# A change to a kernel

A Trainium2 kernel in raw Bass for eight cores. Each change is traced through the code before it is run; then its result is given, and at the end why.

## The inputs

From the reference program:

~~~python
kernel_name = 'mk_dlrm_tower_d1_rec_r8_d5b4e5'
~~~

The reference program's inputs, by name, type and shape, before any split over the cores:

~~~text
dense_ctx: float32 [2048, 16]
ids: int32 [2048, 32]
tbl_0: float32 [1000, 32]
tbl_1: float32 [1000, 32]
tbl_2: float32 [1000, 32]
tbl_3: float32 [125000, 32]
tbl_4: float32 [1000, 32]
tbl_5: float32 [125000, 32]
tbl_6: float32 [1000, 32]
tbl_7: float32 [12500, 32]
tbl_8: float32 [1000, 32]
tbl_9: float32 [125000, 32]
tbl_10: float32 [12500, 32]
tbl_11: float32 [12500, 32]
tbl_12: float32 [125000, 32]
tbl_13: float32 [1000, 32]
tbl_14: float32 [12500, 32]
tbl_15: float32 [125000, 32]
tbl_16: float32 [125000, 32]
tbl_17: float32 [12500, 32]
tbl_18: float32 [1250, 32]
tbl_19: float32 [125000, 32]
tbl_20: float32 [1250, 32]
tbl_21: float32 [12500, 32]
tbl_22: float32 [12500, 32]
tbl_23: float32 [1000, 32]
tbl_24: float32 [1250, 32]
tbl_25: float32 [1250, 32]
tbl_26: float32 [1000, 32]
tbl_27: float32 [1250, 32]
tbl_28: float32 [1000, 32]
tbl_29: float32 [1000, 32]
tbl_30: float32 [1250, 32]
tbl_31: float32 [1000, 32]
W_top1: float32 [145, 512]
b_top1: float32 [512]
W_top2: float32 [512, 256]
b_top2: float32 [256]
W_top3: float32 [256, 1]
L0_rec_W0: float32 [128, 1024]
L0_rec_b0: float32 [128]
L0_rec_W1: float32 [128, 2048]
L0_rec_b1: float32 [128]
L0_rec_W2: float32 [1, 2048]
L0_rec_b2: float32 [1]
~~~

## The kernel

This version passes the check below. Parts that the changes do not touch are left out, as marked.

~~~python
import numpy as np
import concourse.bass as bass
from concourse import mybir
from contextlib import ExitStack
F32 = mybir.dt.float32
F32R = mybir.dt.float32r
I32 = mybir.dt.int32
ALU = mybir.AluOpType
ACT = mybir.ActivationFunctionType
AX = mybir.AxisListType
CORES = 8
B, F, D = 2048 // CORES, 32, 32
O = 128
H = O // 2
DENSE, HID1, HID2 = 16, 512, 256
T = 512
SB = T // D
NQ = B // SB
QUAD = 4
NK = NQ // QUAD
REP = 128 // F
ROT_PAIRS = F // REP // 2
GATHERS = SB * F // 128
SHIFT_S, SHIFT_HALF = 4, F // 2
SHIFT0 = [t % 4 + SHIFT_HALF * (t // 4) for t in range(2 * ROT_PAIRS)]
ROT = 2 * ROT_PAIRS
W0_TILES, W1_TILES, W2_TILES = 4, 16, QUAD
W1_SPLIT = W1_TILES // 2 + 2
AHEAD = 2
PICKED = [None, 0, 1, ROT // 2, 2, 3]
PICKS = len(PICKED)
W = GATHERS * D
LAYER1 = [("L1", u, half, 0) for u in range(ROT_PAIRS) for half in range(2)]
STREAM = LAYER1[0:4] + [("L0", 0, 0, 2)] + LAYER1[4:6] + [("L0", 1, 0, 2)] + LAYER1[6:8]
FIRST_STREAMS = {0: LAYER1[0:6] + [("L0", 0, 0, 1), ("L0", 1, 0, 1)] + LAYER1[6:8],
                 1: (LAYER1[0:2] + [("L0", 0, 0, 1), ("L0", 1, 0, 1)] + LAYER1[2:6] + [("L0", 0, 0, 2)] + LAYER1[6:8]
                     + [("L0", 1, 0, 2)])}
def forms_of(entry):
    kind, u, half, _ = entry
    return "split" if kind == "L1" and half == 1 and u >= 1 else "whole"
P_RING, PART_RING = 8, 4
X_RING, XG_RING, XQ_RING, XREP_RING, DIRECT_RING = 3, 4, 3, 2, 3
LOW_BACK = 2
AT_Z0, AT_Z1 = 3, 6
AT_H1LO, AT_DIRECT = 7, 7
AT_V, AT_LAST_V = 7, 6
LAST_Z2_BY_ACT, LAST_Z2_BY_DVE = (0, 1), (2, 3)
AT_X_MAIN = {(0, 7): 1, (1, 4): 2, (1, 11): 3, **{(q, 9): q + AHEAD for q in range(2, NQ - AHEAD)}}
FIRST_Z0 = {0: 8, 1: 5}
Z2_PRODUCT, Z2_SUM, Z2_OUT = (1, 3), (1, 5), (1, 6)
WARM_UP, WARM_KEEP = 9, 1
W1_PARTS, W2_PARTS = (0, 1), (0, 7)
TOP_LOAD_STEP = 2
XS_AT = {0: [3], 1: [6], 3: [8], 4: [9], 5: [10, 11], 6: [12], 7: [13], 8: [14], 9: [15]}
XS_LATE = {0: [4, 5], 1: [7]}
XQ_AT = {1: [0, 1, 2, 3, 4, 5], 2: [6, 7], 4: [8], 5: [9], 6: [10, 11], 7: [12], 8: [13], 9: [14], 10: [15]}
def gather_after(q, g):
    if q < QUAD:
        return None if q < 3 else 1 + g // 2
    n = (q - QUAD) * GATHERS + g
    return 2 + 7 * n // 8 if q < 2 * QUAD else 20 + 2 * (n - QUAD * GATHERS)
LAST_DENSE = (NQ - 1, 6)
TO_HID1, TO_HID2, TO_Y = [(13, 9), (14, 1), (14, 2), (14, 3)], (15, 3), (15, 5)
HID1_OUT, HID2_OUT, Y_OUT = {(14, 3): (0, 1), (14, 7): (2, 3)}, (15, 6), (15, 7)
MLP_BLOCKS = [(0, 3 * QUAD * SB), (3 * QUAD * SB, B)]
class Slot:
    def __init__(self, entry, step, at):
        self.kind, self.u, self.half, ahead = entry
        self.split = forms_of(entry) == "split"
        self.step, self.at = step, at
        self.q = step + ahead
def all_slots():
    slots = [Slot(e, -1, u) for u, e in enumerate([("L0", 0, 0, 1), ("L0", 1, 0, 1)])]
    for q in range(NQ):
        stream = FIRST_STREAMS.get(q, STREAM if q + AHEAD < NQ else LAYER1)
        slots += [Slot(e, q, at) for at, e in enumerate(stream)]
    part = 0
    for n, x in enumerate(slots):
        x.n = n + 1
        part += x.split
        x.part = part
    return slots
SLOTS = all_slots()
STEPS = {q: [x for x in SLOTS if x.step == q] for q in range(-1, NQ)}
PARTS = [x for x in SLOTS if x.split]
FIRST_L1 = next(x.n for x in SLOTS if x.kind == "L1")
def slot_of(kind, q, u, half=0):
    return next(x for x in SLOTS if (x.kind, x.q, x.u, x.half) == (kind, q, u, half))
def last_of(kind, q):
    return [x for x in SLOTS if (x.kind, x.q) == (kind, q)][-1]
def windows(xs, q, first, rows):
    return bass.AP(tensor=xs.tensor, offset=xs.offset + (2 * F * q + first) * T,
                   ap=[[T, F], [SHIFT_S * T, REP], [1, rows * T]])
def scratch_rows(xs, q, n):
    return bass.AP(tensor=xs.tensor, offset=xs.offset + 2 * F * q * T + GATHERS * D * n,
                   ap=[[T, F], [F * T, 2], [1, GATHERS * D]])
def px_unit(q):
    return q if q < QUAD else QUAD - 1 + q // QUAD
def last_chunk(unit):
    return unit if unit < QUAD else QUAD * (unit - QUAD + 2) - 1
PX_AT = {(0, 6): 1, (1, 2): 2, (1, 9): 3, **{(QUAD * k - AHEAD, 8): QUAD - 1 + k for k in range(1, NK)}}
def build(nc, table, ids, dense_ctx, w0_d, w0x_d, w1_d, w2_d, bias_d, ones_d, pick_d,
          W_top1, b_top1, W_top2, b_top2, W_top3, out):
    ctx = ExitStack()
    with ctx:
        def sb(name, shape, dt=F32):
            return ctx.enter_context(nc.sbuf_tensor(name, shape, dt))
        def ps(name, shape):
            return ctx.enter_context(nc.psum_tensor(name, shape, F32))
        def sem(name):
            return ctx.enter_context(nc.semaphore(name))
        xs = nc.dram_tensor("x_scratch", (NQ, 2 * F, T), F32).ap()
        ids_t = sb("ids_t", [128, NQ * GATHERS + 1], I32)
        idx, base = ids_t[:, 0:NQ * GATHERS], ids_t[:, NQ * GATHERS:NQ * GATHERS + 1]
        XG = sb("XG", [128, XG_RING, GATHERS * D])
# ... lines 116 to 118 left out
        hT_rows = sb("hT_rows", [128, T])
        hT = hT_rows[0:H, :]
        hrep = sb("hrep", [128, 2, 2, T])
        P = sb("P", [128, P_RING, 2, T])
        Phi, Plo = sb("Phi", [128, PART_RING, 2, T], F32R), sb("Plo", [128, PART_RING, 2, T], F32R)
        PX = sb("PX", [128, T])
# ... lines 125 to 128 left out
        Qp = sb("Qp", [128, T])
        ones = sb("ones", [128, QUAD])
        z2m = sb("z2m", [128, NK, QUAD, SB // REP, REP])
        feat = sb("feat", [128, B])
        w0x = sb("w0x", [128, 2, 4, 128])
        w0x_sum, w0x_low = sb("w0x_sum", [128, 4, 128]), sb("w0x_low", [128, 2, 128])
        W0xhi, W0xmix = sb("W0xhi", [128, 4, 128], F32R), sb("W0xmix", [128, 2, 128], F32R)
# ... lines 136 to 138 left out
        W2hi, W2lo = sb("W2hi", [128, W2_TILES, 128], F32R), sb("W2lo", [128, W2_TILES, 128], F32R)
        bias = sb("bias", [128, 3])
        b0t, b1t, b2t = (bias[:, n:n + 1] for n in range(3))
        W2f = sb("W2f", [H, 128])
        wt1, wtz = sb("wt1", [128, HID1]), sb("wtz", [128, HID1])
        wtd, denseT = hT_rows[H:H + DENSE, 0:HID1], h1f_rows[H:H + DENSE, 0:B]
        wt2, wt3 = sb("wt2", [128, HID1 // 128, HID2]), sb("wt3", [128, HID2 // 128, 1])
        bt1, bt2 = sb("bt1", [128, HID1 // 128]), sb("bt2", [128, HID2 // 128])
        hid1, hid2 = sb("hid1", [128, HID1 // 128, B]), sb("hid2", [128, HID2 // 128, B])
        y = xrep[0:1, 0, 0:B]
        w0a, w0b = (hid1[:, 2 * n:2 * n + 2, :].rearrange("p k n -> p (k n)").rearrange("p (t n) -> p t n", n=128)
                    for n in range(2))
        w2 = hid2[:, :, :].rearrange("p k n -> p (k n)").rearrange("p (t n) -> p t n", n=128)
        pick = P[:, P_RING - 1, :, :].rearrange("p t n -> p (t n)").rearrange("p (k n) -> p k n", n=128)
        pz0, picked_banks = ps("pz0", [128, 2, T]), ps("picked_banks", [128, 6, T])
        pz1, pV, pM = (picked_banks[:, 2 * n:2 * n + 2, :] for n in range(3))
        def by_blocks(a):
            return a.rearrange("p (n c) -> p n c", n=REP)
        def piece(k, n):
            if k < QUAD:
                return picked_banks[:, n, W * k:W * k + W]
            return picked_banks[:, QUAD + n // 2, 2 * W * (n % 2) + W * (k - QUAD):2 * W * (n % 2) + W * (k - QUAD) + W]
        second_banks = picked_banks[:, QUAD:6, :].rearrange("p b (n t c) -> p (b n) t c", n=2, c=W)
        def picked(k):
            return picked_banks[:, 0:REP, W * k:W * k + W] if k < QUAD else second_banks[:, :, k - QUAD, :]
        picked_pair = picked_banks[:, 0:REP, W:3 * W].rearrange("p n (t c) -> p t n c", c=W)
        def copy_of(k):
            return by_blocks(xrep[:, 0, :] if k == 0 else xrot[:, 0, PICKED[k], :])
        idx_loaded, idx_ready = sem("idx_loaded"), sem("idx_ready")
        w0_loaded, w0x_loaded, w2_loaded, bias_loaded = (sem("w0_loaded"), sem("w0x_loaded"), sem("w2_loaded"),
                                                         sem("bias_loaded"))
        top_loaded, w1f_loaded = sem("top_loaded"), sem("w1f_loaded")
        w2f_loaded, pick_loaded = sem("w2f_loaded"), sem("pick_loaded")
        pick_done, pick_first, copied = sem("pick_done"), sem("pick_first"), sem("copied")
        h_spread, warm_zero = sem("h_spread"), sem("warm_zero")
        w0_sum, w_hi, w_low_rows, w_lo, z2m_zero = (sem("w0_sum"), sem("w_hi"), sem("w_low_rows"), sem("w_lo"),
                                                    sem("z2m_zero"))
        xg_gathered = [sem(f"xg_gathered{r}") for r in range(XG_RING)]
        xs_written = [sem(f"xs_written{r}") for r in range(XG_RING)]
        xq_loaded = [sem(f"xq_loaded{r}") for r in range(XQ_RING)]
        xqrot_loaded = sem("xqrot_loaded")
        xrep_loaded = [sem(f"xrep_loaded{r}") for r in range(XREP_RING)]
        early_loaded = [sem(f"early_loaded{r}") for r in range(X_RING)]
        across_loaded = {q: sem(f"across_loaded{q}") for q in (1, 2)}
        late_loaded = [sem(f"late_loaded{r}") for r in range(X_RING)]
        h_made = sem("h_made")
        h_loaded = [sem(f"h_loaded{r}") for r in range(2)]
        made = sem("made")
        hi_ready, lo_ready, main_done = sem("hi_ready"), sem("lo_ready"), sem("main_done")
        px_made, pxhi_ready, pxlo_ready = sem("px_made"), sem("pxhi_ready"), sem("pxlo_ready")
        z0_done, z0_read, z1_read = sem("z0_done"), sem("z0_read"), sem("z1_read")
        h1_ready, h1lo_ready, direct_used = sem("h1_ready"), sem("h1lo_ready"), sem("direct_used")
        v_done, q_done, ones_loaded = sem("v_done"), sem("q_done"), sem("ones_loaded")
        z2_sum, z2_ready = sem("z2_sum"), sem("z2_ready")
        hid1_done, hid1_act = sem("hid1_done"), sem("hid1_act")
        hid2_done, hid2_act = sem("hid2_done"), sem("hid2_act")
        y_done, y_copied, stored = sem("y_done"), sem("y_copied"), sem("stored")
        TOP_LOADS = 8
        def gathered(q):
            return xg_gathered[q % XG_RING], 16 * GATHERS * (q // XG_RING + 1)
        def written(q):
            return xs_written[q % XG_RING], 16 * REP * (q // XG_RING + 1)
        def write_scratch(engine, q, parts):
            engine.wait_ge(*gathered(q))
            for n in parts:
                engine.dma_start(scratch_rows(xs, q, n), XG[F * n:F * n + F, q % XG_RING, :].unsqueeze(1)
                                 .broadcast_to([F, 2, GATHERS * D])).then_inc(xs_written[q % XG_RING], 16)
        def turn(q, ring):
            return 16 * (q // ring + 1)
        def turn_past_first(q, ring):
            return 16 * ((q + ring - 1) // ring)
        def z2_of(rows, k):
            return pV[rows, k % 2, 0:SB // REP * QUAD].rearrange("p (n c) -> p c n", c=QUAD)
        def hid1_psum(blk, m):
            first, end = MLP_BLOCKS[blk]
            n = end - first
            if blk == 0:
                return pM[:, m // 2, n * (m % 2):n * (m % 2) + n]
            return pM[:, m, 0:n] if m < 2 else pz0[:, m % 2, 0:n]
        def hid2_psum(blk, m):
            first, end = MLP_BLOCKS[blk]
            return (pz1 if blk else pM)[:, m, 0:end - first]
        block = ctx.enter_context(nc.Block())
        @block.sync
        def _(sp):
            def load_xrep(q):
                if q >= XREP_RING:
                    sp.wait_ge(made, last_of("L0", q - XREP_RING).n)
                    if q - XREP_RING < QUAD:
                        sp.wait_ge(px_made, q - XREP_RING + 1)
                sp.wait_ge(*written(q))
                sp.dma_start(xrep[:, q % XREP_RING, :], xs[q, 0:F, :].unsqueeze(1).broadcast_to([F, REP, T])
                             ).then_inc(xrep_loaded[q % XREP_RING], 16)
            def load_early(q):
                if q >= X_RING:
                    sp.wait_ge(made, slot_of("L1", q - X_RING, 1, 1).n)
                sp.wait_ge(*written(q))
                sp.dma_start(xrot[:, q % X_RING, 0:ROT // 2, :].rearrange("p r t -> p (r t)"),
                             windows(xs, q, SHIFT0[0], ROT // 2)).then_inc(early_loaded[q % X_RING], 16)
            def load_across(q):
                sp.wait_ge(*written(q))
                sp.dma_start(xrot[:, q % X_RING, ROT // 2, :], windows(xs, q, SHIFT0[ROT // 2], 1)).then_inc(across_loaded[q], 16)
            def load_late(q):
                if q >= X_RING:
                    sp.wait_ge(made, last_of("L1", q - X_RING).n)
                    if q - X_RING < QUAD:
                        sp.wait_ge(px_made, q - X_RING + 1)
                sp.wait_ge(*written(q))
                first = ROT // 2 + (q < X_RING)
                sp.dma_start(xrot[:, q % X_RING, first:ROT, :].rearrange("p r t -> p (r t)"),
                             windows(xs, q, SHIFT0[first], ROT - first)).then_inc(late_loaded[q % X_RING], 16)
            def load_xq(q):
                k, c = divmod(q, QUAD)
                rows = slice(F * c, F * c + F)
                if k >= XQ_RING:
                    sp.wait_ge(q_done, k - XQ_RING + 1)
                sp.wait_ge(*written(q))
                sp.dma_start(XQ[rows, k % XQ_RING, :], xs[q, 0:F, :]).then_inc(xq_loaded[k % XQ_RING], 16)
                if k >= 1:
                    if k >= 2:
                        sp.wait_ge(px_made, QUAD + k - 1)
                    sp.dma_start(XQrot[rows, :], xs[q, F // 2:F // 2 + F, :]).then_inc(xqrot_loaded, 16)
            def load_top(n):
                to, of = [(wt1[:, :], W_top1[0:128, :]),
                          (wtz[:, :], W_top1[128:129, :].broadcast_to([128, HID1])),
                          (wtd, W_top1[129:129 + DENSE, :]),
                          (denseT, dense_ctx),
                          (wt2[:, :, :], W_top2.rearrange("(k p) n -> p k n", p=128)),
                          (wt3[:, :, :], W_top3.rearrange("(k p) n -> p k n", p=128)),
                          (bt1[:, :], b_top1.rearrange("(m p) -> p m", p=128)),
                          (bt2[:, :], b_top2.rearrange("(m p) -> p m", p=128))][n]
                sp.dma_start(to, of, allow_slow_non_contiguous=True).then_inc(top_loaded, 16)
            sp.dma_start(ids_t[:, :], ids).then_inc(idx_loaded, 16)
            sp.wait_ge(idx_loaded, 16)
            sp.dma_start(P[:, P_RING - 1, :, :].rearrange("p t n -> p (t n)"), pick_d).then_inc(pick_loaded, 16)
            write_scratch(sp, 0, range(REP))
            sp.dma_start(W1f[:, :, :], w1_d).then_inc(w1f_loaded, 16)
            load_late(0)
            write_scratch(sp, 1, range(REP))
            load_xrep(1)
            load_early(1)
            load_across(1)
            write_scratch(sp, 2, range(REP))
            load_xrep(2)
# ... lines 283 to 300 left out
            for blk, (first, end) in enumerate(MLP_BLOCKS):
                sp.wait_ge(y_copied, blk + 1)
                sp.dma_start(out[first:end, :].rearrange("n o -> o n"), y[:, first:end]).then_inc(stored, 16)
            sp.wait_ge(stored, 16 * len(MLP_BLOCKS))
        @block.gpsimd
        def _(pool):
            def gather(q, g):
                if q == 1 and g == 0:
                    pool.wait_ge(pick_done, 3)
                if q >= XG_RING and g == 0:
                    pool.wait_ge(*written(q - XG_RING))
                after = gather_after(q, g)
                if after is not None:
                    pool.wait_ge(made, after)
                n = q * GATHERS + g
                nc.gpsimd.indirect_dma_start(XG[:, q % XG_RING, D * g:D * g + D], None, table,
                                             bass.IndirectOffsetOnAxis(ap=idx[:, n:n + 1], axis=0)
                                             ).then_inc(xg_gathered[q % XG_RING], 16)
# ... lines 319 to 323 left out
        def _(dve):
            def product(x):
                ring = x.n - 1
                if ring >= P_RING:
                    before = SLOTS[ring - P_RING]
                    if before.split:
                        dve.wait_ge(lo_ready, before.part)
                    else:
                        dve.wait_ge(main_done, before.n)
                pair = xrot[:, x.q % X_RING, 2 * x.u:2 * x.u + 2, :]
                if 2 * x.u >= ROT // 2:
                    dve.wait_ge(late_loaded[x.q % X_RING], turn(x.q, X_RING))
                    if x.q in across_loaded:
                        dve.wait_ge(across_loaded[x.q], 16)
                if x.q == 0:
                    dve.wait_ge(copied, PICKS if x.kind == "L1" else (1, 3)[x.u])
                elif 2 * x.u < ROT // 2:
                    dve.wait_ge(early_loaded[x.q % X_RING], turn_past_first(x.q, X_RING))
                if x.kind == "L1" and x.q == 0:
                    dve.wait_ge(h_spread, x.half + 1)
                    other = pV[:, x.half, :]
                elif x.kind == "L1":
                    dve.wait_ge(h_loaded[x.q % 2], 2 * turn_past_first(x.q, 2))
                    other = hrep[:, x.q % 2, x.half, :]
                else:
                    other = xrep[:, x.q % XREP_RING, :]
                    if x.q == 0:
                        if x.u == 0:
                            pair = picked_pair
                            other = by_blocks(other).unsqueeze(1).broadcast_to([128, 2, REP, W])
                            nc.vector.tensor_tensor(P[:, ring % P_RING, :, :].rearrange("p t (n c) -> p t n c", n=REP),
                                                    pair, other, ALU.mult).then_inc(made, 1)
                            return
                    else:
                        dve.wait_ge(xrep_loaded[x.q % XREP_RING], turn_past_first(x.q, XREP_RING))
                nc.vector.tensor_tensor(P[:, ring % P_RING, :, :], pair,
                                        other.unsqueeze(1).broadcast_to([128, 2, T]), ALU.mult).then_inc(made, 1)
            def low_part(x):
                if not x.split:
                    return
                dve.wait_ge(hi_ready, x.part)
                whole = P[:, (x.n - 1) % P_RING, :, :]
                r = (x.part - 1) % PART_RING
                nc.vector.tensor_tensor(Plo[:, r, :, :], whole, Phi[:, r, :, :].bitcast(F32),
                                        ALU.subtract).then_inc(lo_ready, 1)
            def px_product(unit):
                if unit >= 1:
                    dve.wait_ge(pxlo_ready, unit)
                if unit < QUAD:
# ... lines 373 to 379 left out
                    else:
                        dve.wait_ge(late_loaded[unit % X_RING], turn(unit, X_RING))
                    dve.wait_ge(xrep_loaded[unit % XREP_RING], turn_past_first(unit, XREP_RING))
                    one = xrep[:, unit % XREP_RING, :]
                    other = xrot[:, unit % X_RING, ROT // 2, :]
                else:
                    k = unit - QUAD + 1
                    dve.wait_ge(xqrot_loaded, 16 * QUAD * k)
                    dve.wait_ge(xq_loaded[k % XQ_RING], QUAD * turn(k, XQ_RING))
                    one, other = XQ[:, k % XQ_RING, :], XQrot[:, :]
                nc.vector.tensor_tensor(PX[:, :], one, other, ALU.mult).then_inc(px_made, 1)
            def px_low(unit):
                dve.wait_ge(pxhi_ready, unit + 1)
                nc.vector.tensor_tensor(PXlo[:, unit % 2, :], PX[:, :], PXhi[:, unit % 2, :].bitcast(F32),
                                        ALU.subtract).then_inc(pxlo_ready, 1)
            def h1_low(q):
                dve.wait_ge(h1_ready, q + 1)
                nc.vector.tensor_tensor(h1[H:128, :], h1f, h1[0:H, :].bitcast(F32),
                                        ALU.subtract).then_inc(h1lo_ready, 1)
            def direct_sum(q):
                dve.wait_ge(z0_read, q + 1)
                dve.wait_ge(z1_read, q + 1)
                nc.vector.tensor_reduce(feat[:, SB * q:SB * q + SB],
                                        direct[:, q % DIRECT_RING, :].rearrange("p (b d) -> p b d", d=D),
                                        AX.X, ALU.add).then_inc(direct_used, 1)
            def z2_product(k):
                if k >= 1:
                    dve.wait_ge(z2_sum, k)
                dve.wait_ge(v_done, QUAD * (k + 1))
                dve.wait_ge(xq_loaded[k % XQ_RING], QUAD * turn(k, XQ_RING))
                nc.vector.tensor_tensor(Qp[:, :], pV[:, k % 2, :], XQ[:, k % XQ_RING, :], ALU.mult).then_inc(q_done, 1)
            nc.vector.memset(Qp[:, :], 0.0).then_inc(warm_zero, 1)
            dve.wait_ge(idx_loaded, 16)
# ... lines 413 to 415 left out
            dve.wait_ge(w0x_loaded, 16)
            nc.vector.tensor_tensor(w0x_sum[:, :, :], w0x[:, 0, :, :], w0x[:, 1, :, :], ALU.add).then_inc(w0_sum, 1)
            nc.vector.memset(z2m[:, :, :, :, :], 0.0).then_inc(z2m_zero, 1)
            dve.wait_ge(w_hi, 1)
# ... lines 420 to 428 left out
            def w1_low():
                dve.wait_ge(w_hi, 2)
                dve.wait_ge(w1f_loaded, 16)
                nc.vector.tensor_tensor(W1lo[:, :, :], W1f[:, W1_SPLIT:W1_TILES, :], W1hi[:, :, :].bitcast(F32),
                                        ALU.subtract).then_inc(w_lo, 1)
            def w2_low():
                dve.wait_ge(w_hi, 3)
                dve.wait_ge(w2_loaded, 16)
                nc.vector.tensor_tensor(W2lo[:, :, :], w2, W2hi[:, :, :].bitcast(F32), ALU.subtract).then_inc(w_lo, 1)
            order = [x for q in range(NQ) for x in STEPS[q]]
            behind = [None] * LOW_BACK + order
            for q in range(NQ):
                for x in STEPS[q]:
# ... lines 442 to 453 left out
                    if q >= 1 and x.at == AT_H1LO:
                        h1_low(q - 1)
                    if q >= 1 and x.at == AT_DIRECT:
                        direct_sum(q - 1)
                    if q >= QUAD and (q % QUAD, x.at) == Z2_PRODUCT:
                        z2_product(q // QUAD - 1)
            for x in order[-LOW_BACK:]:
# ... lines 461 to 469 left out
        def _(act):
            def high_part(x):
                if not x.split:
                    return
                if x.part > PART_RING:
                    act.wait_ge(main_done, PARTS[x.part - 1 - PART_RING].n)
                act.wait_ge(made, x.n)
                whole = P[:, (x.n - 1) % P_RING, :, :]
                nc.scalar.copy(Phi[:, (x.part - 1) % PART_RING, :, :], whole).then_inc(hi_ready, 1)
            def px_high(unit):
                act.wait_ge(px_made, unit + 1)
                if unit >= 2:
                    act.wait_ge(z0_done, last_chunk(unit - 2) + 1)
                nc.scalar.copy(PXhi[:, unit % 2, :], PX[:, :]).then_inc(pxhi_ready, 1)
            def z0_out(q):
                act.wait_ge(z0_done, q + 1)
                if q == 1:
                    act.wait_ge(h_spread, 2)
                elif q >= 2:
                    act.wait_ge(h_loaded[(q - 1) % 2], 2 * turn_past_first(q - 1, 2))
                nc.scalar.activation(hT, pz0[0:H, q % 2, :], ACT.Relu,
                                     bias=b0t[0:H, :]).then_inc(h_made, 1)
                if q >= DIRECT_RING:
                    act.wait_ge(direct_used, q - DIRECT_RING + 1)
                nc.scalar.activation(direct[0:H, q % DIRECT_RING, :], pz0[H:128, q % 2, :], ACT.Relu,
                                     bias=b0t[H:128, :]).then_inc(z0_read, 1)
            def spread_h(q):
                act.wait_ge(h_made, q + 1)
                if q >= 2:
                    act.wait_ge(made, last_of("L1", q - 2).n)
                for half in range(2):
                    act.dma_start(hrep[:, q % 2, half, :], hT[F * half:F * half + F, :].unsqueeze(1)
                                  .broadcast_to([F, REP, T])).then_inc(h_loaded[q % 2], 16)
            def z1_out(q):
                act.wait_ge(main_done, last_of("L1", q).n)
                z = pz1[:, q % 2, :]
                if q >= 1:
                    act.wait_ge(v_done, q)
                if q + 1 < NQ:
                    nc.scalar.activation(h1[0:H, :], z[0:H, :], ACT.Relu, bias=b1t[0:H, :])
                nc.scalar.activation(h1f, z[0:H, :], ACT.Relu, bias=b1t[0:H, :]).then_inc(h1_ready, 1)
                nc.scalar.activation(direct[H:128, q % DIRECT_RING, :], z[H:128, :], ACT.Relu,
                                     bias=b1t[H:128, :]).then_inc(z1_read, 1)
            def z2_out(k, parts=range(REP)):
                act.wait_ge(z2_sum, k + 1)
                if k == 0:
                    act.wait_ge(z2m_zero, 1)
                for b in parts:
                    rows = slice(D * b, D * b + D)
                    nc.scalar.activation(z2m[rows, k, :, :, b], z2_of(rows, k), ACT.Relu,
                                         bias=b2t[rows, :]).then_inc(z2_ready, 1)
            act.wait_ge(idx_loaded, 16)
            act.dma_start(hid1[:, :, :].rearrange("p k n -> p (k n)"), w0_d).then_inc(w0_loaded, 16)
            act.dma_start(w0x[:, :, :, :].rearrange("p k t n -> p (k t n)"), w0x_d).then_inc(w0x_loaded, 16)
            act.dma_start(bias[:, :], bias_d).then_inc(bias_loaded, 16)
            act.wait_ge(w0_sum, 2)
            nc.scalar.copy(W0xhi[:, :, :], w0x_sum[:, :, :]).then_inc(w_hi, 1)
            act.wait_ge(pick_done, 1)
            nc.scalar.copy(copy_of(0), picked(0)).then_inc(copied, 1)
            act.wait_ge(pick_done, 3)
            for k in (4, 5):
                nc.scalar.copy(copy_of(k), picked(k)).then_inc(copied, 1)
            px_high(0)
            for k in (1, 2, 3):
                nc.scalar.copy(copy_of(k), picked(k)).then_inc(copied, 1)
# ... lines 535 to 537 left out
            nc.scalar.copy(W1hi[:, :, :], W1f[:, W1_SPLIT:W1_TILES, :]).then_inc(w_hi, 1)
            act.dma_start(w2, w2_d).then_inc(w2_loaded, 16)
            act.dma_start(W2f[:, :], w2_d[0:H, W2_TILES - 1, :]).then_inc(w2f_loaded, 16)
            act.dma_start(ones[:, :], ones_d).then_inc(ones_loaded, 16)
            def w2_high():
                act.wait_ge(w2_loaded, 16)
                nc.scalar.copy(W2hi[:, :, :], w2).then_inc(w_hi, 1)
            def hid1_out(blk, parts=range(HID1 // 128)):
                first, end = MLP_BLOCKS[blk]
                for m in parts:
                    act.wait_ge(hid1_done, 4 * blk + (2 * (m // 2) + 2 if blk == 0 else m + 1))
                    nc.scalar.activation(hid1[:, m, first:end], hid1_psum(blk, m), ACT.Relu,
                                         bias=bt1[:, m:m + 1]).then_inc(hid1_act, 1)
            def hid2_out(blk):
                first, end = MLP_BLOCKS[blk]
                for m in range(HID2 // 128):
                    act.wait_ge(hid2_done, 2 * blk + m + 1)
                    nc.scalar.activation(hid2[:, m, first:end], hid2_psum(blk, m), ACT.Relu,
                                         bias=bt2[:, m:m + 1]).then_inc(hid2_act, 1)
            def y_out(blk):
                first, end = MLP_BLOCKS[blk]
                act.wait_ge(y_done, blk + 1)
                nc.scalar.copy(y[:, first:end], pM[0:1, 0, 0:end - first]).then_inc(y_copied, 1)
            for q in range(NQ):
                for x in STEPS[q]:
                    high_part(x)
                    if (q, x.at) == W2_PARTS:
                        w2_high()
                    if (q, x.at) in PX_AT:
                        px_high(PX_AT[q, x.at])
                    if q < NQ - 1 and x.at == FIRST_Z0.get(q, AT_Z0):
                        z0_out(q + 1)
                        spread_h(q + 1)
                    if q >= 1 and x.at == AT_Z1:
                        z1_out(q - 1)
                    if q >= QUAD and (q % QUAD, x.at) == Z2_OUT:
                        z2_out(q // QUAD - 1)
                    if (q, x.at) in HID1_OUT:
                        act.wait_ge(top_loaded, 16 * TOP_LOADS)
                        hid1_out(0, HID1_OUT[q, x.at])
                    if (q, x.at) == HID2_OUT:
                        hid2_out(0)
# ... lines 580 to 585 left out
            y_out(1)
        @block.tensor
        def _(pe):
            def main(x):
                if x.kind == "L0":
                    acc, full_w = pz0[:, x.q % 2, :], W0f[:, 2 * x.u:2 * x.u + 2, :]
                    opens, closes = x.u == 0, False
                    if opens and x.q >= 2:
                        pe.wait_ge(z0_read, x.q - 1)
                else:
                    first = W1_TILES // 2 * x.half + 2 * x.u
                    acc, full_w = pz1[:, x.q % 2, :], W1f[:, first:first + 2, :]
                    split = slice(first - W1_SPLIT, first - W1_SPLIT + 2)
                    opens, closes = (x.u, x.half) == (0, 0), x is last_of("L1", x.q)
                    if opens and x.q >= 2:
                        pe.wait_ge(z1_read, x.q - 1)
                    if x.n == FIRST_L1:
                        pe.wait_ge(w1f_loaded, 16)
                if x.split:
                    r = (x.part - 1) % PART_RING
                    if x.part == 1:
                        pe.wait_ge(w_lo, 2)
                    hi_w, lo_w = W1hi[:, split, :], W1lo[:, split, :]
                    pe.wait_ge(hi_ready, x.part)
                    for t in range(2):
                        nc.tensor.matmul(acc, lo_w[:, t, :], Phi[:, r, t, :], start=opens and t == 0, stop=False)
                        nc.tensor.matmul(acc, hi_w[:, t, :], Phi[:, r, t, :], start=False, stop=False)
                    pe.wait_ge(lo_ready, x.part)
                    for t in range(2):
                        last = nc.tensor.matmul(acc, hi_w[:, t, :], Plo[:, r, t, :], start=False,
                                                stop=closes and t == 1)
                else:
                    pe.wait_ge(made, x.n)
                    for t in range(2):
                        last = nc.tensor.matmul(acc, full_w[:, t, :], P[:, (x.n - 1) % P_RING, t, :],
                                                start=opens and t == 0, stop=closes and t == 1)
                last.then_inc(main_done, 1)
            def x_main(q):
                pe.wait_ge(pxlo_ready, px_unit(q) + 1)
                acc, r = pz0[:, q % 2, :], px_unit(q) % 2
                rows, n = (slice(0, 128), 0) if q < QUAD else (slice(F * (q % QUAD), F * (q % QUAD) + F), 1)
                nc.tensor.matmul(acc, W0xmix[rows, n, :], PXhi[rows, r, :], start=False, stop=False)
                nc.tensor.matmul(acc, W0xhi[rows, n, :], PXlo[rows, r, :], start=False, stop=True).then_inc(z0_done, 1)
            def layer2(q):
                c, k = q % QUAD, q // QUAD
                if q + 1 == NQ:
                    pe.wait_ge(w2f_loaded, 16)
                    pe.wait_ge(h1_ready, NQ)
                    nc.tensor.matmul(pV[:, k % 2, :], W2f[:, :], h1f, start=False, stop=True).then_inc(v_done, 1)
                    return
                pe.wait_ge(h1lo_ready, q + 1)
# ... lines 637 to 641 left out
            def layer2_sum(k):
                if k == 0:
                    pe.wait_ge(ones_loaded, 16)
                pe.wait_ge(q_done, k + 1)
                for n in range(SB // REP):
                    last = nc.tensor.matmul(pV[:, k % 2, QUAD * n:QUAD * n + QUAD], Qp[:, 128 * n:128 * n + 128],
                                            ones[:, :], start=True, stop=True)
                last.then_inc(z2_sum, 1)
            def to_hid1(blk, part=0):
                first, end = MLP_BLOCKS[blk]
                quads = slice(first // (QUAD * SB), end // (QUAD * SB))
                z2 = z2m[:, quads, :, :, :].rearrange("p k c n b -> p (k c n b)")
                def dense(m):
                    nc.tensor.matmul(hid1_psum(blk, m), wtd[:, 128 * m:128 * m + 128], denseT[:, first:end],
                                     start=True, stop=False)
                def features(m):
                    nc.tensor.matmul(hid1_psum(blk, m), wt1[:, 128 * m:128 * m + 128], feat[:, first:end],
                                     start=False, stop=False)
                def layer2_sums(m):
                    nc.tensor.matmul(hid1_psum(blk, m), wtz[:, 128 * m:128 * m + 128], z2,
                                     start=False, stop=True).then_inc(hid1_done, 1)
                pe.wait_ge(top_loaded, 16 * TOP_LOADS)
                if blk == 0:
# ... lines 665 to 680 left out
            def last_dense():
                first, end = MLP_BLOCKS[1]
                pe.wait_ge(z0_read, NQ)
                pe.wait_ge(y_copied, 1)
                for m in range(HID1 // 128):
                    nc.tensor.matmul(hid1_psum(1, m), wtd[:, 128 * m:128 * m + 128], denseT[:, first:end],
                                     start=True, stop=False)
            def to_hid2(blk):
                first, end = MLP_BLOCKS[blk]
                if blk == 1:
                    pe.wait_ge(z1_read, NQ)
                for k in range(HID1 // 128):
                    pe.wait_ge(hid1_act, 4 if blk == 0 else 4 + k + 1)
                    for m in range(HID2 // 128):
                        last = nc.tensor.matmul(hid2_psum(blk, m), wt2[:, k, 128 * m:128 * m + 128],
                                                hid1[:, k, first:end], start=k == 0, stop=k == 3)
                        if k == 3:
                            last.then_inc(hid2_done, 1)
            def to_y(blk):
                first, end = MLP_BLOCKS[blk]
                for k in range(HID2 // 128):
                    pe.wait_ge(hid2_act, 2 * blk + (k + 1 if blk else 2))
                    last = nc.tensor.matmul(pM[0:1, 0, 0:end - first], wt3[:, k, :], hid2[:, k, first:end],
                                            start=k == 0, stop=k == 1)
                last.then_inc(y_done, 1)
            def keep_warm(count):
                for n in range(count):
                    nc.tensor.matmul(pz0[:, 1, :], Qp[:, 0:128], Qp[:, :], start=True, stop=True)
            pe.wait_ge(warm_zero, 1)
            keep_warm(WARM_UP)
            pe.wait_ge(pick_loaded, 16)
            pe.wait_ge(*gathered(0))
            def pick_one(k, n):
                rows = slice(F * n, F * n + F)
                return nc.tensor.matmul(piece(k, n), pick[rows, k, :], XG[rows, 0, :], start=True, stop=True)
            for k in range(QUAD):
                for n in range(REP):
# ... lines 718 to 723 left out
                    pick_one(QUAD, n)
                    pick_one(QUAD + 1, n).then_inc(pick_done if first else pick_first, 1)
            pe.wait_ge(w0_sum, 1)
            for x in STEPS[-1]:
                main(x)
            pe.wait_ge(w_lo, 1)
            x_main(0)
            keep_warm(WARM_KEEP)
            pe.wait_ge(copied, PICKS)
            pe.wait_ge(h_made, 1)
            for half in range(2):
                nc.tensor.matmul(pV[:, half, :], pick[0:H, PICKS + half, :], hT, start=True, stop=True).then_inc(h_spread, 1)
            for q in range(NQ):
                for x in STEPS[q]:
                    main(x)
                    if (q, x.at) in AT_X_MAIN:
                        x_main(AT_X_MAIN[q, x.at])
                    if q >= 1 and x.at == (AT_V if q < NQ - 1 else AT_LAST_V):
                        if q == 1:
                            pe.wait_ge(w_lo, 3)
                        layer2(q - 1)
                    if (q, x.at) == LAST_DENSE:
                        last_dense()
                    if q >= QUAD and (q % QUAD, x.at) == Z2_SUM:
                        layer2_sum(q // QUAD - 1)
                    if (q, x.at) in TO_HID1:
                        to_hid1(0, TO_HID1.index((q, x.at)))
# ... lines 751 to 757 left out
def rotations():
    i, s = np.divmod(np.arange(128), REP)
    return (i[:, None] + np.array(SHIFT0)[None, :] + SHIFT_S * s[:, None]) % F
def laid_out(inputs):
    W0 = np.asarray(inputs["L0_rec_W0"]).reshape(O, F, F)
    W1 = np.asarray(inputs["L0_rec_W1"]).reshape(O, H, F)
    W2 = np.asarray(inputs["L0_rec_W2"]).reshape(H, F)
    i, m = np.arange(128)[:, None] // REP, rotations()
    w0a = W0[:, i, m[:, :W0_TILES]].transpose(1, 2, 0)
    w0b = W0[:, m[:, :W0_TILES], i].transpose(1, 2, 0).copy()
    w0b[::REP, 0, :] = 0
    f, across = np.arange(F), (np.arange(F) + F // 2) % F
    pair = W0[:, f, across].T
    w0x = np.zeros((2, 4, 128, O), W0.dtype)
    for term, rows in enumerate((pair[:F // 2], pair[F // 2:])):
        for half in range(2):
            w0x[term, 2 * half, 128 // 2 * half:128 // 2 * (half + 1):REP] = rows
            for c in range(QUAD):
                w0x[term, 2 * half + 1, F * c + F // 2 * half:F * c + F // 2 * (half + 1)] = rows
    w1 = np.concatenate([W1[:, i + F * half, m].transpose(1, 2, 0) for half in range(2)], axis=1)
    pick = np.zeros((128, PICKS + 2, 128), np.float32)
    for k in range(PICKS):
        of = np.arange(128) // REP if k == 0 else m[:, PICKED[k]]
        for n in range(REP):
            pick[F * n + of, k, np.arange(128)] = 1
    for half in range(2):
        pick[F * half + np.arange(128) // REP, PICKS + half, np.arange(128)] = 1
    w2 = np.zeros((128, W2_TILES, 128), W2.dtype)
    for c in range(QUAD):
        w2[:, c, F * c:F * c + F] = np.concatenate([W2, W2])
    tables = [np.asarray(inputs[f"tbl_{n}"]) for n in range(F)]
    first_row = np.cumsum([0] + [t.shape[0] for t in tables[:-1]])
    shared = {"table": np.concatenate(tables), "w1": w1, "w2": w2,
              "w0": np.concatenate([w0a, w0b], axis=1).reshape(128, -1), "w0x": w0x.transpose(2, 0, 1, 3).reshape(128, -1),
              "pick": pick.reshape(128, -1), "ones": np.kron(np.eye(QUAD, dtype=np.float32), np.ones((F, 1), np.float32)),
              "bias": np.stack([np.broadcast_to(np.asarray(inputs["L0_rec_b" + n]), 128) for n in "012"], axis=1)}
    for name in ("W_top1", "b_top1", "W_top2", "b_top2", "W_top3"):
        shared[name] = np.asarray(inputs[name])
    shared = {name: np.ascontiguousarray(a) for name, a in shared.items()}
    ids = np.asarray(inputs["ids"]).reshape(CORES, B, F)
    ids = ids.reshape(CORES, NQ, REP, GATHERS, F).transpose(0, 2, 4, 1, 3).reshape(CORES, 128, -1)
    base = np.broadcast_to(np.tile(first_row, REP).astype(ids.dtype)[:, None], (CORES, 128, 1))
    ids = np.concatenate([ids, base], axis=2)
    dense = np.asarray(inputs["dense_ctx"]).reshape(CORES, B, DENSE).transpose(0, 2, 1)
    own = [{"ids": np.ascontiguousarray(ids[c]), "dense": np.ascontiguousarray(dense[c])} for c in range(CORES)]
    return shared, own
def kernel(**inputs):
    import concourse.bacc as bacc
    from concourse.bass_utils import run_bass_kernel_spmd
    shared, own = laid_out(inputs)
    nc = bacc.Bacc("TRN2", target_bir_lowering=False, num_devices=CORES)
    d = {name: nc.dram_tensor("in_" + name, a.shape, mybir.dt.from_np(a.dtype), kind="ExternalInput").ap()
         for name, a in {**shared, **own[0]}.items()}
    out = nc.dram_tensor("y_out", (B, 1), F32, kind="ExternalOutput").ap()
    build(nc, d["table"], d["ids"], d["dense"], d["w0"], d["w0x"], d["w1"], d["w2"], d["bias"], d["ones"], d["pick"],
          d["W_top1"], d["b_top1"], d["W_top2"], d["b_top2"], d["W_top3"], out)
    maps = [{"in_" + name: a for name, a in {**shared, **mine}.items()} for mine in own]
    r = run_bass_kernel_spmd(nc, maps, core_ids=list(range(CORES)))
    return np.concatenate([core["y_out"] for core in r.results])
~~~

## The check

Each version is built for the chip and then run in the instruction-level simulator with its race detector on. The run must end, and the outputs must be finite and agree with the reference within bounds. A version can fail by a data race, a semaphore race, a deadlock, NaN or inf, wrong values, a read of memory that it has not written, or a refusal by the build. The simulator fills memory that was never written with NaN and refuses most reads of bytes that still belong to an earlier tile.

## Change 1, to the kernel above

~~~diff
--- before.py
+++ after.py
@@ -47,6 +47,7 @@
 LAST_Z2_BY_ACT, LAST_Z2_BY_DVE = (0, 1), (2, 3)
 AT_X_MAIN = {(0, 7): 1, (1, 4): 2, (1, 11): 3, **{(q, 9): q + AHEAD for q in range(2, NQ - AHEAD)}}
 FIRST_Z0 = {0: 8, 1: 5}
+AT_SPREAD = (0, 8)
 Z2_PRODUCT, Z2_SUM, Z2_OUT = (1, 3), (1, 5), (1, 6)
 WARM_UP, WARM_KEEP = 9, 1
 W1_PARTS, W2_PARTS = (0, 1), (0, 7)
@@ -99,7 +100,7 @@
 def last_chunk(unit):
     return unit if unit < QUAD else QUAD * (unit - QUAD + 2) - 1
 PX_AT = {(0, 6): 1, (1, 2): 2, (1, 9): 3, **{(QUAD * k - AHEAD, 8): QUAD - 1 + k for k in range(1, NK)}}
-def build(nc, table, ids, dense_ctx, w0_d, w0x_d, w1_d, w2_d, bias_d, ones_d, pick_d,
+def build(nc, table, ids, dense_ctx, w0_d, w0x_d, w1_d, w2_d, bias_d, ones_d, pick_d, spread_d,
           W_top1, b_top1, W_top2, b_top2, W_top3, out):
     ctx = ExitStack()
     with ctx:
@@ -146,12 +147,15 @@
         bt1, bt2 = sb("bt1", [128, HID1 // 128]), sb("bt2", [128, HID2 // 128])
         hid1, hid2 = sb("hid1", [128, HID1 // 128, B]), sb("hid2", [128, HID2 // 128, B])
         y = xrep[0:1, 0, 0:B]
+        spread = feat[0:H, :].rearrange("p (k n) -> p k n", n=128)
         w0a, w0b = (hid1[:, 2 * n:2 * n + 2, :].rearrange("p k n -> p (k n)").rearrange("p (t n) -> p t n", n=128)
                     for n in range(2))
         w2 = hid2[:, :, :].rearrange("p k n -> p (k n)").rearrange("p (t n) -> p t n", n=128)
-        pick = P[:, P_RING - 1, :, :].rearrange("p t n -> p (t n)").rearrange("p (k n) -> p k n", n=128)
+        pick_flat = P[:, P_RING - 1, :, :].rearrange("p t n -> p (t n)")[:, 0:PICKS * 128]
+        pick = pick_flat.rearrange("p (k n) -> p k n", n=128)
         pz0, picked_banks = ps("pz0", [128, 2, T]), ps("picked_banks", [128, 6, T])
         pz1, pV, pM = (picked_banks[:, 2 * n:2 * n + 2, :] for n in range(3))
+        spread_banks = pV, pM
         def by_blocks(a):
             return a.rearrange("p (n c) -> p n c", n=REP)
         def piece(k, n):
@@ -169,6 +173,7 @@
                                                          sem("bias_loaded"))
         top_loaded, w1f_loaded = sem("top_loaded"), sem("w1f_loaded")
         w2f_loaded, pick_loaded = sem("w2f_loaded"), sem("pick_loaded")
+        spread_loaded = sem("spread_loaded")
         pick_done, pick_first, copied = sem("pick_done"), sem("pick_first"), sem("copied")
         h_spread, warm_zero = sem("h_spread"), sem("warm_zero")
         w0_sum, w_hi, w_low_rows, w_lo, z2m_zero = (sem("w0_sum"), sem("w_hi"), sem("w_low_rows"), sem("w_lo"),
@@ -270,7 +275,7 @@
                 sp.dma_start(to, of, allow_slow_non_contiguous=True).then_inc(top_loaded, 16)
             sp.dma_start(ids_t[:, :], ids).then_inc(idx_loaded, 16)
             sp.wait_ge(idx_loaded, 16)
-            sp.dma_start(P[:, P_RING - 1, :, :].rearrange("p t n -> p (t n)"), pick_d).then_inc(pick_loaded, 16)
+            sp.dma_start(pick_flat, pick_d).then_inc(pick_loaded, 16)
             write_scratch(sp, 0, range(REP))
             sp.dma_start(W1f[:, :, :], w1_d).then_inc(w1f_loaded, 16)
             load_late(0)
@@ -339,11 +344,11 @@
                     dve.wait_ge(copied, PICKS if x.kind == "L1" else (1, 3)[x.u])
                 elif 2 * x.u < ROT // 2:
                     dve.wait_ge(early_loaded[x.q % X_RING], turn_past_first(x.q, X_RING))
-                if x.kind == "L1" and x.q == 0:
-                    dve.wait_ge(h_spread, x.half + 1)
-                    other = pV[:, x.half, :]
+                if x.kind == "L1" and x.q < len(spread_banks):
+                    dve.wait_ge(h_spread, 2 * x.q + x.half + 1)
+                    other = spread_banks[x.q][:, x.half, :]
                 elif x.kind == "L1":
-                    dve.wait_ge(h_loaded[x.q % 2], 2 * turn_past_first(x.q, 2))
+                    dve.wait_ge(h_loaded[x.q % 2], 32 * (x.q // 2))
                     other = hrep[:, x.q % 2, x.half, :]
                 else:
                     other = xrep[:, x.q % XREP_RING, :]
@@ -399,6 +404,8 @@
             def direct_sum(q):
                 dve.wait_ge(z0_read, q + 1)
                 dve.wait_ge(z1_read, q + 1)
+                if q == 0:
+                    dve.wait_ge(h_spread, 2 * len(spread_banks))
                 nc.vector.tensor_reduce(feat[:, SB * q:SB * q + SB],
                                         direct[:, q % DIRECT_RING, :].rearrange("p (b d) -> p b d", d=D),
                                         AX.X, ALU.add).then_inc(direct_used, 1)
@@ -483,10 +490,10 @@
                 nc.scalar.copy(PXhi[:, unit % 2, :], PX[:, :]).then_inc(pxhi_ready, 1)
             def z0_out(q):
                 act.wait_ge(z0_done, q + 1)
-                if q == 1:
-                    act.wait_ge(h_spread, 2)
-                elif q >= 2:
-                    act.wait_ge(h_loaded[(q - 1) % 2], 2 * turn_past_first(q - 1, 2))
+                if 1 <= q <= len(spread_banks):
+                    act.wait_ge(h_spread, 2 * q)
+                elif q >= 1:
+                    act.wait_ge(h_loaded[(q - 1) % 2], 32 * ((q - 1) // 2))
                 nc.scalar.activation(hT, pz0[0:H, q % 2, :], ACT.Relu,
                                      bias=b0t[0:H, :]).then_inc(h_made, 1)
                 if q >= DIRECT_RING:
@@ -495,7 +502,7 @@
                                      bias=b0t[H:128, :]).then_inc(z0_read, 1)
             def spread_h(q):
                 act.wait_ge(h_made, q + 1)
-                if q >= 2:
+                if q >= 4:
                     act.wait_ge(made, last_of("L1", q - 2).n)
                 for half in range(2):
                     act.dma_start(hrep[:, q % 2, half, :], hT[F * half:F * half + F, :].unsqueeze(1)
@@ -522,6 +529,7 @@
             act.dma_start(hid1[:, :, :].rearrange("p k n -> p (k n)"), w0_d).then_inc(w0_loaded, 16)
             act.dma_start(w0x[:, :, :, :].rearrange("p k t n -> p (k t n)"), w0x_d).then_inc(w0x_loaded, 16)
             act.dma_start(bias[:, :], bias_d).then_inc(bias_loaded, 16)
+            act.dma_start(feat[0:H, :], spread_d).then_inc(spread_loaded, 16)
             act.wait_ge(w0_sum, 2)
             nc.scalar.copy(W0xhi[:, :, :], w0x_sum[:, :, :]).then_inc(w_hi, 1)
             act.wait_ge(pick_done, 1)
@@ -567,7 +575,8 @@
                         px_high(PX_AT[q, x.at])
                     if q < NQ - 1 and x.at == FIRST_Z0.get(q, AT_Z0):
                         z0_out(q + 1)
-                        spread_h(q + 1)
+                        if q + 1 >= len(spread_banks):
+                            spread_h(q + 1)
                     if q >= 1 and x.at == AT_Z1:
                         z1_out(q - 1)
                     if q >= QUAD and (q % QUAD, x.at) == Z2_OUT:
@@ -730,14 +739,20 @@
             x_main(0)
             keep_warm(WARM_KEEP)
             pe.wait_ge(copied, PICKS)
-            pe.wait_ge(h_made, 1)
-            for half in range(2):
-                nc.tensor.matmul(pV[:, half, :], pick[0:H, PICKS + half, :], hT, start=True, stop=True).then_inc(h_spread, 1)
+            pe.wait_ge(spread_loaded, 16)
+            def spread_rows(q):
+                pe.wait_ge(h_made, q + 1)
+                for half in range(2):
+                    nc.tensor.matmul(spread_banks[q][:, half, :], spread[:, half, :], hT,
+                                     start=True, stop=True).then_inc(h_spread, 1)
+            spread_rows(0)
             for q in range(NQ):
                 for x in STEPS[q]:
                     main(x)
                     if (q, x.at) in AT_X_MAIN:
                         x_main(AT_X_MAIN[q, x.at])
+                    if (q, x.at) == AT_SPREAD:
+                        spread_rows(1)
                     if q >= 1 and x.at == (AT_V if q < NQ - 1 else AT_LAST_V):
                         if q == 1:
                             pe.wait_ge(w_lo, 3)
@@ -775,13 +790,14 @@
             for c in range(QUAD):
                 w0x[term, 2 * half + 1, F * c + F // 2 * half:F * c + F // 2 * (half + 1)] = rows
     w1 = np.concatenate([W1[:, i + F * half, m].transpose(1, 2, 0) for half in range(2)], axis=1)
-    pick = np.zeros((128, PICKS + 2, 128), np.float32)
+    pick = np.zeros((128, PICKS, 128), np.float32)
     for k in range(PICKS):
         of = np.arange(128) // REP if k == 0 else m[:, PICKED[k]]
         for n in range(REP):
             pick[F * n + of, k, np.arange(128)] = 1
+    spread = np.zeros((H, 2, 128), np.float32)
     for half in range(2):
-        pick[F * half + np.arange(128) // REP, PICKS + half, np.arange(128)] = 1
+        spread[F * half + np.arange(128) // REP, half, np.arange(128)] = 1
     w2 = np.zeros((128, W2_TILES, 128), W2.dtype)
     for c in range(QUAD):
         w2[:, c, F * c:F * c + F] = np.concatenate([W2, W2])
@@ -789,7 +805,7 @@
     first_row = np.cumsum([0] + [t.shape[0] for t in tables[:-1]])
     shared = {"table": np.concatenate(tables), "w1": w1, "w2": w2,
               "w0": np.concatenate([w0a, w0b], axis=1).reshape(128, -1), "w0x": w0x.transpose(2, 0, 1, 3).reshape(128, -1),
-              "pick": pick.reshape(128, -1), "ones": np.kron(np.eye(QUAD, dtype=np.float32), np.ones((F, 1), np.float32)),
+              "pick": pick.reshape(128, -1), "spread": spread.reshape(H, -1), "ones": np.kron(np.eye(QUAD, dtype=np.float32), np.ones((F, 1), np.float32)),
               "bias": np.stack([np.broadcast_to(np.asarray(inputs["L0_rec_b" + n]), 128) for n in "012"], axis=1)}
     for name in ("W_top1", "b_top1", "W_top2", "b_top2", "W_top3"):
         shared[name] = np.asarray(inputs[name])
@@ -809,7 +825,7 @@
     d = {name: nc.dram_tensor("in_" + name, a.shape, mybir.dt.from_np(a.dtype), kind="ExternalInput").ap()
          for name, a in {**shared, **own[0]}.items()}
     out = nc.dram_tensor("y_out", (B, 1), F32, kind="ExternalOutput").ap()
-    build(nc, d["table"], d["ids"], d["dense"], d["w0"], d["w0x"], d["w1"], d["w2"], d["bias"], d["ones"], d["pick"],
+    build(nc, d["table"], d["ids"], d["dense"], d["w0"], d["w0x"], d["w1"], d["w2"], d["bias"], d["ones"], d["pick"], d["spread"],
           d["W_top1"], d["b_top1"], d["W_top2"], d["b_top2"], d["W_top3"], out)
     maps = [{"in_" + name: a for name, a in {**shared, **mine}.items()} for mine in own]
     r = run_bass_kernel_spmd(nc, maps, core_ids=list(range(CORES)))
~~~

### Trace

1. Hunks in order.
 - `AT_SPREAD = (0, 8)`: a new place in the PE loop.
 - `build` gains `spread_d`.
 - `spread` is a view of `feat[0:H, :]`. `pick_flat` takes 768 of the 1024 columns of P slot 7. `spread_banks = pV, pM`.
 - New semaphore `spread_loaded`. The pick DMA targets `pick_flat`.
 - `product`: L1 for q=0 and q=1 reads PSUM, with `h_spread` thresholds. Later q waits `h_loaded` at 32*(q//2).
 - `direct_sum(0)` waits `h_spread` 4.
 - `z0_out` gets new waits for reuse of hT.
 - `spread_h` waits on `made` only from q=4.
 - ACT issues the spread DMA into `feat`. `spread_h` is skipped for q=1.
 - PE: `spread_rows(0)`, and `spread_rows(1)` at (0,8).
 - Host: `pick` has 6 blocks, `spread` is (64, 2, 128), and `d["spread"]` is passed in position.

2. Shapes. B is 256, so `feat[0:64, :]` is 64 x 256 and `spread_d` is 64 x (2*128) = 64 x 256. The view "p (k n)" gives k=2, n=128. `pick_d` is 128 x 768 and `PICKS * 128` is 768. The new `build` argument follows `pick_d` in both signature and call. The host's spread columns carry the old formula for blocks 6 and 7, with rows F*half + j//4, at most 63. No SBUF is added.

3. Is the new matmul legal? `spread[:, half, :]` is K=64, M=128, fp32 from partition 0; hT is 64 x 512 from partition 0. The output `spread_banks[q][:, half, :]` is 512 fp32, one whole bank. pV is banks 2 and 3 of `picked_banks`, pM is 4 and 5. Each matmul uses start and stop in its own bank, so the `has_written` clearing over a whole bank that the Trainium skill's PSUM page describes touches no open group there.

4. Are the spread weights present when read? ACT issues `act.dma_start(feat[0:H, :], spread_d).then_inc(spread_loaded, 16)`, and PE does `pe.wait_ge(spread_loaded, 16)` before `spread_rows(0)`. One DMA with its own semaphore means 16 is the full count.

5. Can `feat` be overwritten before `spread_rows(1)` has read it? The only other printed writer is `direct_sum(q)`, columns 16q to 16q+15, the first at (1,7). It waits `h_spread` 4, set by the second matmul of `spread_rows(1)` on completion. Matmuls complete in order, so 4 covers all four reads. Calls for q=1 to 15 follow on the DVE behind that wait. `features` reads `feat` only in the top MLP, after every column has been rewritten. An unseen use of `feat` cannot be judged.

6. P slot 7 reuse. The product with n=8 has ring 7, below `P_RING`, so it takes no ring wait. Formerly `h_spread` protected pick blocks 6 and 7. With two step -1 slots, n=8 is (0,5), L1 u=2 half=1 of q=0. It waits `copied` PICKS and `h_spread` 2. PE issued every pick matmul before `spread_rows(0)`, so 2 implies they are finished. The narrower DMA leaves columns 768 to 1023 unwritten, but pick stops at 768 and the product writes all 1024.

7. Are pM's banks free at (0,8)? They held picks 4 and 5, read by ACT copies. PE waits `copied` 6 before `spread_rows(0)`, hence before `spread_rows(1)`. `picked_pair` covers only banks 0 to 3. `px_product(0)` is partly left out, but `x_main(0)` waits its low part. The next printed pM writer is the top MLP near (13,9), after PE has waited `made` or `hi_ready` for all L1 q=1 products. No two engines meet there.

8. Do DVE reads of pM get the right half? For q=1, half 0 waits 3 and half 1 waits 4; increments 3 and 4 come from halves 0 and 1. While DVE reads bank 4, PE may write bank 5, a different bank. The other input is `xrot` in SBUF, so only one tensor input is in PSUM. For q=0 the thresholds stay 1 and 2.

9. hT reuse. `z0_out(1)` waits `h_spread` 2 and `z0_out(2)` waits 4, so PE has read both. `z0_out(3)` waits `h_loaded[0]` at 32, which `spread_h(2)` gives with two DMAs of 16. `z0_out(4)` waits `h_loaded[1]` at 32, from `spread_h(3)`. `z0_out(5)` waits `h_loaded[0]` at 64, and `z0_out(15)` waits `h_loaded[0]` at 32*7=224, from q=2,4,...,14: seven calls, 224.

10. hrep. Products at q=2 and 3 wait 32, q=4 waits 64, q=15 waits `h_loaded[1]` at 224 (3,5,...,15: seven calls). Could two calls be in flight on one semaphore? `spread_h(4)` comes after `z0_out(3)` waited for the full 32, so intermediate counts do not mix. The removed `made` wait for q=3 guarded readers of hrep[1], and the one for q=2 guarded none; q=0 already read pV, and q=1 no longer reads hrep. From q=4 the guard on L1 q-2 remains.

11. Deadlock at the new PE wait? At (0,8) PE has done `main` and needs `h_made` 2. `FIRST_Z0[0]` is 8, so ACT runs `z0_out(1)` at (0,8), needing `z0_done` 2 and `h_spread` 2. `x_main(1)` is at (0,7) on PE, earlier, after L0 q=1 at (0,6) and (0,7). Slot (0,8) is L1 u=3 half=0, a whole form needing only `made`. DVE's step 1 product waits `h_spread` 3; before that it has issued the products through (0,9) and, two behind, the low parts through (0,7). Split slots (0,3) and (0,5) are therefore covered. The exact place of `px_low(1)` is left out. The old first product of step 1 also waited on `z0_out(1)`, through hrep, so the low part had to precede step 1 already. `w2_high` at (0,7) needs only its DMA. Slot (0,9), whose low part comes in step 1, is after `spread_rows(1)` on PE, so no cycle forms.

12. Is `h_spread` ambiguous? Only PE increments it, in order, and 3 and 4 need `h_made` 2, which follows ACT's wait for 2. `direct_sum(0)` at (1,7) finds 4 already required by the half 1 product at (1,1).

13. Weighing. No fault is found in the printed lines. The riskiest new access is the weight view in `feat` against the first `direct_sum`, closed by `dve.wait_ge(h_spread, 2 * len(spread_banks))`; second is pM, closed by `copied`. Residual doubt lies in left-out lines that could use `feat`, pM or `h_loaded`. The forecast is a pass.

Verdict before the run: it passes the check (chance of passing: 90 in 100).

### Result

The version passed the check. It also gave the right result on a Trainium2 chip.

## Why change 1 passed

A near version deadlocked:

~~~text
DeadlockException: Deadlock detected!
simulate(): machine quiescent with 34 timeline(s) still parked — deadlock:
  Core 0: PE waits for DVE, DVE waits for PE.
  Core 0: PE is stuck at I-2049 (Matmult, kernel.py:624): lo_ready (Sem148) is 2 and must be >= 3. DVE I-694 (TensorTensor, kernel.py:372) would add 1, but comes 3 instructions after I-688, where DVE is stuck; 45 more instructions would add to it.
  Core 0: DVE is stuck at I-688 (TensorTen
~~~

From that version to this one:

~~~diff
--- before.py
+++ after.py
@@ -48,5 +48,5 @@
 AT_X_MAIN = {(0, 7): 1, (1, 4): 2, (1, 11): 3, **{(q, 9): q + AHEAD for q in range(2, NQ - AHEAD)}}
 FIRST_Z0 = {0: 8, 1: 5}
-AT_SPREAD = (0, 9)
+AT_SPREAD = (0, 8)
 Z2_PRODUCT, Z2_SUM, Z2_OUT = (1, 3), (1, 5), (1, 6)
 WARM_UP, WARM_KEEP = 9, 1
~~~

The place most easily broken is where PE runs `spread_rows(1)`. DVE's first step-1 product, slot (1,0), is L1 u=0 half=0 of q=1 and waits `h_spread` 3, which only `spread_rows(1)` gives. Slot (0,9) (u=3, half=1) is split and is part 3, after (0,3) and (0,5). Its `low_part` runs `LOW_BACK = 2` slots later, at (1,1), behind that product.

`AT_SPREAD = (0, 8)` keeps order. PE's `main` at (0,8) is a whole form and waits only `made` 11. `spread_rows(1)` then needs `h_made` 2, from `z0_out(1)`, which follows `x_main(1)` at (0,7). DVE is released before PE reaches part 3.

With (0, 9), `spread_rows(1)` comes after `main` of (0,9), which does `pe.wait_ge(lo_ready, x.part)` with 3. The message shows this: `lo_ready` is 2 and must be >= 3, and I-694, which would add 1, comes 3 instructions after I-688, where DVE is stuck. The message breaks off there, but `h_spread` cannot pass 2 before `spread_rows(1)`, so DVE cannot have passed the (1,0) product, and the one line that differs is what frees it. The deciding rule comes from the code: each queue issues in order, and a wait must not precede on its queue the work its producer needs. The weights in `feat` are kept until `h_spread` is 4, which the (1,1) product already waits for on the DVE's queue before `direct_sum(0)` waits for it again; removal of the latter wait is not run.

The trace in hindsight. Step 11 decided it: it put the low part of (0,9) in step 1 and `spread_rows(1)` before that slot on PE. The near version's message confirms that dependence. Step 5 is false in "after every column has been rewritten": block 0 of the top MLP reads columns 0 to 191 from steps 13 and 14, before `direct_sum(14)` and `direct_sum(15)`; only its own columns, q=0 to 11, need rewriting, so the conclusion stands. Step 13 ranked `feat` and pM as riskiest, though the margin of one slot in step 11 was thinner. Steps 5, 7, 11 and 13 left doubts on omitted lines (`feat`, `px_product`, the place of `px_low(1)`); the pass settles these for the simulator, and the chip run gave right values.

To carry over. When a product on one engine is made to wait for work placed in another engine's slot loop, check which slots' delayed low parts sit behind that product, and that the new work comes before the first matmul needing them.
